# A change to a kernel

A Trainium2 kernel in raw Bass. Each change is traced through the code before it is run; then its result is given, and at the end why.

## The inputs

The reference program's inputs, by name, type and shape:

~~~text
x: float32 [4096, 128]
adj: float32 [4096, 4096]
L0_gnn_context: float32 [4096, 256]
L0_gnn_W_common: float32 [128, 256]
L0_gnn_w_left: float32 [128]
L0_gnn_b_left: float32 []
L0_gnn_w_right: float32 [128]
L0_gnn_b_right: float32 []
L0_ffn_Wr: float32 [128, 8]
L0_ffn_br: float32 [8]
L0_ffn_ln_g: float32 [8, 128]
L0_ffn_ln_b: float32 [8, 128]
L0_ffn_W1: float32 [8, 128, 512]
L0_ffn_b1: float32 [8, 512]
L0_ffn_W2: float32 [8, 512, 128]
L0_ffn_b2: float32 [8, 128]
~~~

## The kernel

This version passes the check below. Parts that the changes do not touch are left out, as marked.

~~~python
import concourse.bass as bass
from concourse import mybir
from contextlib import ExitStack
FP32 = mybir.dt.float32
FP32R = mybir.dt.float32r
U32 = mybir.dt.uint32
ALU = mybir.AluOpType
BF16 = mybir.dt.bfloat16
I32 = mybir.dt.int32
U8 = mybir.dt.uint8
ACT = mybir.ActivationFunctionType
AX_X = mybir.AxisListType.X
P = 128
N = 4096
D = 128
T = N // P
KC = 256 // P
IT = 4
G = T // IT
GI = IT * P
JC = 512
C = N // JC
JB = JC // P
RING = 4
NB = N // P
E = 8
H = 512
HB = H // P
DA = D + 1
# ... lines 30 to 36 stand in the diff
EARLY_TESTS = 1
TEST_AHEAD = 3
W1_GROUP = 3
PW = D + 2
TR = 2 * P
REGION = N + TR
NT = 2 * N // TR + E - 1
EARLY = 16
OPENED = 32
LATE = 2 * E
UNROLL = 8
LAST = (NT - 1) // UNROLL
XS = 4
PADS = E * REGION
SPARE = NT - 2 * N // TR
class Count:
    def __init__(self, engine, sem):
        self.engine, self.sem, self.base, self.n = engine, sem, 0, 0
    def __call__(self, instruction):
        instruction.then_inc(self.sem, 1)
        self.n += 1
        self.wait()
    def mark(self, instruction):
        instruction.then_inc(self.sem, 1)
        self.n += 1
    def wait(self, but=0):
        self.engine.wait_ge(self.sem, self.base + self.n - but)
    def enter(self, i, per_step):
        self.outside, self.per_step = self.base + self.n, per_step
        self.base, self.n = self.outside + i * per_step, 0
    def leave(self, steps):
        assert self.n == self.per_step, (self.n, self.per_step)
        self.base, self.n = self.outside + steps * self.per_step, 0
def build(nc, x, adj, context, W_common, w_left, b_left, w_right, b_right,
          Wr, br, ln_g, ln_b, W1, b1, W2, b2, out):
    ctx = ExitStack()
    with ctx:
        def sb(name, shape, dt=FP32):
            return ctx.enter_context(nc.sbuf_tensor(name, shape, dt))
        def sem(name):
            return ctx.enter_context(nc.semaphore(name))
# ... lines 78 to 81 left out
        xt = sb("x_rows", [P, T, D])
        xh_all = sb("x_norm_aug", [P, T, DA + 1])
# ... lines 84 to 87 left out
        ctx_sb = wide[:, :].rearrange("p (t k) -> p t k", t=T)
# ... lines 89 to 100 left out
        before = sb("before", [P, P], BF16)
        wc_sb = sb("w_common", [P, KC * P])
        wlr = sb("w_left_right", [P, 2])
# ... lines 104 to 108 left out
        lr = sb("left_right", [P, 2, T])
        rmax = sb("r_max", [P, 6])
        wv = sb("right_weight", [P, T])
        lR = sb("left_plus_R", [P, T])
        stats = sb("stats", [P, T, 6])
        ms = sb("mean_scratch", [P, 8, T])
        half = sb("minus_half", [P, T])
        quarter_d, inverse_d, eps = (sb(n, [P, XT]) for n in ("quarter_d", "inverse_d", "eps"))
# ... lines 117 to 139 left out
        dest = sb("dest", [P, T, 2])
# ... lines 141 to 146 left out
        counts = sb("late_counts", [P, 2, LATE])
        past = sb("tiles_past", [P, LATE])
        upto = sb("up_to", [P, LATE, LATE])
        sums_upto = sb("counts_up_to", [P, LATE, LATE])
        tiles_i = sb("tiles_per_expert_int", [P, 2, E], I32)
        kk = sb("tile_numbers", [P, NT])
        cmp = sb("tile_past_expert", [P, 2, LATE * (NT - EARLY)])
        tab = sb("tile_table", [P, 4, NT])
        table = sb("tile_table_int", [P, 2, NT], I32)
        pad_at = sb("pad_rows", [P, E], I32)
        dq = sb("tile_dest", [P, UNROLL, 2], U32)
        gq = sb("tile_gate", [P, UNROLL, 2])
        yo = sb("y_out", [P, UNROLL, 2, D])
        w1_hi = sb("w1_high", [P, E * H])
        taken = sb("tiles_taken_early", [P, 2, E])
        with ExitStack() as graph_layer:
            ring = graph_layer.enter_context(nc.sbuf_tensor("adj_ring", [P, RING, IT, JC], FP32))
        w1e = sb("w1_of_tile", [P, 2, 2, H], FP32R)
        hT = sb("hidden_T", [P, 2, HB, TR])
        xs = sb("tile_rows", [P, XS, 2, PW])
        yb = sb("y_biased", [P, 2, 2, D])
        xT_hi = sb("tile_T_high", [P, 2, TR], FP32R)
        xT_lo = sb("tile_T_low", [P, 2, TR], FP32R)
        sb("rest_of_ring", [P, RING * IT * JC - 2 * 2 * H - 2 * HB * TR - XS * 2 * PW - 2 * 2 * TR - 2 * 2 * D])
        QT = T // 4
        flat_xh = xh_all[:].rearrange("p t d -> p (t d)")
        flat_masks = mring[:].rearrange("p a b c -> p (a b c)").bitcast(FP32)
        flat_ring = ring[:].rearrange("p a b c -> p (a b c)")
        res = [flat[:, n * 2 * QT * D:(n + 1) * 2 * QT * D].rearrange("p (k t d) -> p k t d", k=2, t=QT)
               for flat, n in ((flat_xh, 0), (flat_xh, 1), (flat_masks, 0), (flat_ring, 0))]
        ps = ctx.enter_context(nc.psum_tensor("psum", [P, 8, 512], FP32))
# ... lines 178 to 184 stand in the diff
        adj_ld = [sem(f"adj_loaded{k}") for k in range(RING)]
        consts, rows_sb = sem("consts_ready"), sem("folded_rows_sb")
        dve_own, act_own, pool_own, pool_held = sem("dve_own"), sem("act_own"), sem("pool_own"), sem("pool_held")
        folded, folded_sb = sem("folded"), sem("folded_sb")
        ctxT_ps, ctxT_sb, ctxT_used = sem("ctxT_ps"), sem("ctxT_sb"), sem("ctxT_used")
        rowmax, maxes_ps, allmax, v_ready, beta_in, beta_ok = (
            sem(n) for n in ("rowmax", "row_maxima_everywhere", "allmax", "v_ready", "beta_in", "beta_row_ok"))
        brow_ps, left_out, left_in = sem("brow_ps"), sem("left_rows_out"), sem("left_row_in")
        var_ready, rstd_ready = sem("var_ready"), sem("rstd_ready")
        tested_first, tested, turned, masked, p_free = (
            sem(n) for n in ("first_adj_tested", "adj_tested", "adj_turned", "masked", "p_free"))
        sums_free, first_sums = sem("sums_free"), sem("first_sums_done")
        y_ready, yT_ps, yT_sb, lg_ps, lg_in, lg_exp = (sem(n) for n in ("y_ready", "yT_ps", "yT_sb", "lg_ps", "lg_in", "lg_exp"))
        rden_ok, relu_ok, x_new, stats_ok, norm_ok = (sem(n) for n in ("rden_ok", "relu_ok", "x_new", "stats_ok", "norm_ok"))
        xn_ready, pay_ready, either_ok, rank_ps, slot_ok, scattered = (sem(n) for n in ("xn_ready", "pay_ready", "either_ok", "rank_ps", "slot_ok", "scattered"))
        lnb_ps, bias_ready, table_ok, pads_out = sem("lnb_ps"), sem("bias_ready"), sem("table_ok"), sem("pads_out")
        xs_ld = [sem(f"rows_loaded{k}") for k in range(XS)]
        x_turned, xT_sb = sem("x_turned"), sem("xT_sb")
        w1_high, w1_split, x_low = sem("w1_high"), sem("w1_split"), sem("x_low")
        w1_there, last_var = sem("w1_there"), sem("last_var")
        w1_scaled, pads_known = sem("w1_scaled"), sem("pads_known")
        early_out = sem("early_rows_out")
        x_stats, x_norm_ok, xh_first, xh_ok = sem("x_stats"), sem("x_norm_ok"), sem("xh_first"), sem("xh_ok")
        h_ps, h_gelu, spares_set, spares_out = sem("h_ps"), sem("h_gelu"), sem("spares_set"), sem("spares_out")
        y_ps, y_added, y_gated, row_info = sem("y_ps"), sem("y_added"), sem("y_gated"), sem("row_info")
        sent = [sem(f"result_sent{k}") for k in range(UNROLL)]
        PIECES = ((0, 0, QT), (1, 0, QT), (2, 0, QT), (3, 0, QT // 2), (3, QT // 2, QT))
        res_ld, summed, stored = [sem(f"results_loaded{k}") for k in range(len(PIECES))], sem("summed"), sem("stored")
        adj_v = adj.rearrange("(g p i) (c j) -> g c p i j", p=P, i=IT, j=JC)
        out_v = out.rearrange("(g p i) d -> p g (i d)", p=P, i=IT)
# ... lines 215 to 219 left out
            else:
                engine.wait_ge(tested, n - EARLY_TESTS + 1)
        def by_group(rows):
            return rows.rearrange("p (g i) d -> p g (i d)", i=IT)
        def steps(engine, body, before):
            for k in range(EARLY):
                for serve in before.get(k, ()):
                    serve()
                body(k // UNROLL, k % UNROLL)
            for serve in before.get(EARLY, ()):
                serve()
            with engine.Fori(EARLY // UNROLL, LAST) as h:
                for q in range(UNROLL):
                    body(h, q)
            for q in range(NT - UNROLL * LAST):
                for serve in before.get(UNROLL * LAST + q, ()):
                    serve()
                body(LAST, q)
        def shifted(h, q, d):
            return h + (q + d) // UNROLL, (q + d) % UNROLL
        def exists(h, q):
            return not (isinstance(h, int) and not 0 <= UNROLL * h + q < NT)
        block = ctx.enter_context(nc.Block())
        @block.sync
        def _(sp):
            def load(n):
                sp.dma_start(ring[:, n % RING], adj_v[n // C, n % C]).then_inc(adj_ld[n % RING], 16)
            def context_in(k):
                at = slice(CT * k, CT * (k + 1))
                sp.dma_start(by_group(ctx_sb[:, at]), context_v[:, k * CT // IT:(k + 1) * CT // IT]).then_inc(ld_ctx[k], 16)
# ... lines 250 to 255 stand in the diff
            for k in range(4, 8):
                context_in(k)
            load(0)
            load(1)
            x_in(1)
            load(2)
            load(3)
            def lefts_out(k):
                if k:
                    sp.wait_ge(lefts, k)
                else:
                    sp.wait_ge(beta_in, 1)
                sp.dma_start(left_rows.rearrange("(g p i) -> p g i", p=P, i=IT)[:, 2 * k:2 * k + 2],
                             lR[:, XT * k:XT * (k + 1)].rearrange("p (g i) -> p g i", i=IT)).then_inc(left_out, 16)
            def left_row_in(g):
                sp.wait_ge(left_out, 16 * (g // 2 + 1))
                if g >= 2:
                    sp.wait_ge(beta_ok, g)
                sp.dma_start(left_row[:], left_rows[g * GI:(g + 1) * GI].rearrange("(a j) -> a j", a=1).broadcast_to([P, GI])).then_inc(left_in, 16)
            for n in range(RING, G * C):
                if n == RING + 3:
                    lefts_out(0)
                if n == RING + 5:
                    left_row_in(1)
                if n % (2 * C) == 2 * C - 1 and n < 6 * C:
                    lefts_out((n + 1) // (2 * C))
                if n % C == 1 and n > C + 1:
                    left_row_in(n // C)
                if n == RING:
                    x_in(2)
                if n == RING + 2:
                    x_in(3)
                if n == 2 * C:
                    sp.wait_ge(spares_set, 1)
                    sp.dma_start(routed_rows[PADS:PADS + SPARE * TR].rearrange("(j p) w -> p j w", p=P), padt[:, 0:2 * SPARE]).then_inc(spares_out, 16)
                if n == 3 * C:
                    sp.wait_ge(ctxT_ps, PAIRS)
                    sp.wait_ge(lefts, 1)
                    sp.dma_start(w1.rearrange("p (e h) -> p e h", e=E), W1.rearrange("e d h -> d e h")).then_inc(ld_w1, 16)
                if n == 5 * C:
                    sp.wait_ge(lefts, 3)
                    sp.dma_start(w2.rearrange("p (e k d) -> p e k d", e=E, k=HB), W2.rearrange("e (k p) d -> p e k d", p=P)).then_inc(ld_w2, 16)
                wait_tested(sp, n - RING)
                load(n)
            def pads(e0, e1):
                sp.wait_ge(pads_known, 1)
                for e in range(e0, e1):
                    at = sp.value_load(pad_at[0:1, e:e + 1], min_val=e * REGION, max_val=e * REGION + N)
                    sp.dma_start(routed_rows[bass.ds(at, TR)].rearrange("(a p) w -> p a w", p=P), padt[:, 2 * e:2 * e + 2]).then_inc(pads_out, 16)
            def all_rows_out():
                sp.wait_ge(pads_out, 16 * E)
                sp.wait_ge(table_ok, 2)
                sp.wait_ge(scattered, 16 * 2 * T)
            wait_tested(sp, G * C - 1)
            sp.wait_ge(early_out, 1)
            sp.wait_ge(table_ok, 1)
            def rows_in(h, q):
                if not (isinstance(h, int) and UNROLL * h + q < XS):
                    sp.wait_ge(row_info, UNROLL * h + (q + 1 - XS))
                at = sp.value_load(table[0:1, 1, bass.ds(UNROLL * h + q, 1)], min_val=0, max_val=PADS + (SPARE - 1) * TR)
                sp.dma_start(xs[:, q % XS], routed_rows[bass.ds(at, TR)].rearrange("(a p) w -> p a w", p=P)).then_inc(xs_ld[q % XS], 16)
            steps(sp, rows_in, {12: (lambda: pads(0, 3),), 13: (lambda: pads(3, 6),), 14: (lambda: pads(6, E),),
                                EARLY: (all_rows_out,)})
            def piece_in(n):
                k, t0, t1 = PIECES[n]
                for o in range(2):
                    sp.dma_start(res[k][:, o, t0:t1],
                                 results[o * N:(o + 1) * N].rearrange("(p t) d -> p t d", p=P)[:, QT * k + t0:QT * k + t1]).then_inc(res_ld[n], 16)
            def piece_out(n):
                k, t0, t1 = PIECES[n]
                sp.wait_ge(summed, n + 1)
                sp.dma_start(out_v[:, (QT * k + t0) // IT:(QT * k + t1) // IT], by_group(res[k][:, 0, t0:t1])).then_inc(stored, 16)
            for q in range(UNROLL):
                sp.wait_ge(sent[q], 32 * (OPENED // UNROLL))
# ... lines 330 to 332 left out
            for q in range(UNROLL):
                sp.wait_ge(sent[q], 32 * ((NT - q + UNROLL - 1) // UNROLL))
# ... lines 335 to 338 left out
            sp.wait_ge(stored, 16 * len(PIECES))
        @block.gpsimd
        def _(pool):
# ... lines 342 to 357 left out
            nc.gpsimd.iota(dest[:], pattern=[[1, T], [N, 2]], base=0, channel_multiplier=T,
# ... lines 359 to 381 left out
            def x_moments(k):
                pool.wait_ge(x_stats, k + 1)
                at = slice(XT * k, XT * (k + 1))
                moments([stats[:, at, n] for n in range(6)], [ms[:, n, at] for n in range(8)], XT, x_norm_ok, 2 * k - 2,
                        xh[:, at, D])
            pool.wait_ge(consts, 3)
            pool.wait_ge(var_ready, 1)
            nc.gpsimd.tensor_tensor(ms[:, 5, 0:XT], ms[:, 4, 0:XT], half[:, 0:XT], ALU.pow).then_inc(rstd_ready, 1)
# ... lines 390 to 410 left out
            def post(g):
# ... lines 412 to 425 left out
                if g == G - 2:
# ... lines 427 to 432 left out
            def low_w1(e):
                at = slice(e * H, (e + 1) * H)
                pool.wait_ge(w1_high, e + 1)
                nc.gpsimd.tensor_tensor(w1[:, at], w1[:, at], w1_hi[:, at], ALU.subtract).then_inc(w1_split, 1)
# ... lines 437 to 446 left out
            pool.dma_start(b2_row[:], b2.rearrange("(a e) d -> a (e d)", a=1).broadcast_to([P, E * D])).then_inc(ld_bias, 16)
            for g in range(G - 1):
                post(g)
            for i in range(3):
                scatter(G - 2, i)
            last_power(0)
            scatter(G - 2, 3)
            ROWS_AT = 4
            def second_power():
                pool.wait_ge(scattered, 16 * 2 * IT * (G - 1))
                last_power(1)
            def last_rows():
                destinations(G - 1, G - 1 + ROWS_AT)
                for i in range(IT):
                    scatter(G - 1, i)
            def send(h, q):
                pool.wait_ge(y_gated, UNROLL * h + (q + 1))
                carry_wait(UNROLL * h + (q + G - (1 if isinstance(h, int) and UNROLL * h + q < ROWS_AT else 0)))
                for a in range(2):
                    pool.indirect_dma_start(out=results, out_offset=bass.IndirectOffsetOnAxis(ap=dq[:, q, a:a + 1], axis=0),
                                            in_=yo[:, q, a], in_offset=None).then_inc(sent[q], 16)
            steps(pool, send, {1: (second_power,), ROWS_AT: (last_rows,)})
        @block.scalar
        def _(act):
            own = Count(act, act_own)
            def test(n):
                act.wait_ge(adj_ld[n % RING], 16 * (n // RING + 1))
                if n >= RING:
                    act.wait_ge(turned, n - RING + 1)
                for k in range(2):
# ... lines 477 to 485 stand in the diff
            nc.scalar.activation(wrows[:, 1], ps[:, 4, 0:KC * P], ACT.Copy).then_inc(rows_sb, 1)
            for n in range(PAIRS):
                act.wait_ge(ctxT_ps, n + 1)
                if n >= 2:
                    act.wait_ge(ctxT_used, n - 1)
                nc.scalar.activation(ctxT[:, n % 2], ps[:, 5 + n % 2], ACT.Copy).then_inc(ctxT_sb, 1)
            act.wait_ge(folded, 3)
            nc.scalar.activation(wrows[:, 0], ps[:, 2, 0:KC * P], ACT.Copy).then_inc(rows_sb, 1)
            act.wait_ge(allmax, 1)
            nc.scalar.activation(xh[:, :, D], lr[:, 1], ACT.Exp, bias=rmax[:, 3:4], scale=SLOPE).then_inc(v_ready, 1)
            nc.scalar.activation(wv[:], lr[:, 1], ACT.Exp, bias=rmax[:, 2:3], scale=1.0 - SLOPE).then_inc(v_ready, 1)
            def beta_exp(g):
                if g == 0:
                    act.wait_ge(brow_ps, 1)
                    row = ps[:, BETA]
                else:
                    act.wait_ge(left_in, 16 * g)
                    row = left_row[:].rearrange("p (q i) -> p i q", i=IT)
                if g >= 2:
                    act.wait_ge(masked, (g - 1) * NB)
                nc.scalar.activation(beta_row[:, g % 2], row, ACT.Exp, scale=SLOPE - 1.0).then_inc(beta_ok, 1)
            def save_sums(g):
                for k, (s, n) in enumerate(((first_sums, g + 1), (p_free, (g + 1) * NB))):
                    act.wait_ge(s, n)
                    nc.scalar.activation(gsum[:, 2 * k:2 * k + 2].rearrange("p b d -> p (b d)"),
                                         ps[:, SUMS + k, 0:2 * DA], ACT.Copy).then_inc(sums_free, 1)
            def post_relu(g):
                act.wait_ge(rden_ok, g + 1)
                for i in range(IT):
                    last = nc.scalar.activation(y1[:, i], gsum[:, i, 0:D], ACT.Relu, scale=rden[:, i:i + 1])
# ... lines 516 to 535 left out
            def normal_x(k):
                act.wait_ge(x_norm_ok, 2 * k)
                for t in range(XT * k, XT * (k + 1)):
                    nc.scalar.activation(xh[:, t, 0:D], xt[:, t], ACT.Identity, scale=ms[:, 6, t:t + 1], bias=ms[:, 7, t:t + 1]).then_inc(xh_ok, 1)
            def scale_w1(e):
                act.wait_ge(lnb_ps, e + 1)
                at = slice(e * H, (e + 1) * H)
                nc.scalar.activation(w1[:, at], w1[:, at], ACT.Copy, scale=gcol[:, e:e + 1]).then_inc(w1_scaled, 1)
            def high_w1(e):
                act.wait_ge(w1_scaled, e + 1)
                at = slice(e * H, (e + 1) * H)
                nc.scalar.activation(w1_hi[:, at].bitcast(FP32R), w1[:, at], ACT.Copy).then_inc(w1_high, 1)
# ... lines 548 to 567 left out
            def group(g):
                for c in range(C):
                    if g * C + c + TEST_AHEAD < G * C:
# ... lines 571 to 573 left out
                    if g == G - 1 and c == 7:
# ... lines 575 to 577 left out
                    if c == 6 and g < G - 1:
# ... lines 579 to 584 left out
            for g in range(1, G):
# ... lines 586 to 608 left out
            save_sums(G - 1)
# ... lines 610 to 616 left out
            between = {4: (lambda: post_T(G - 1),),
                      6: (lambda: post_exp(G - 1),),
# ... lines 619 to 622 left out
        def _(dve):
# ... lines 624 to 627 left out
                own.mark(nc.vector.tensor_tensor(m[0], v[1], v[4], ALU.add))
                own.mark(nc.vector.tensor_tensor(m[1], v[1], v[4], ALU.subtract))
                own(nc.vector.tensor_tensor(m[2], v[2], v[5], ALU.add))
                own.mark(nc.vector.tensor_scalar(m[3], m[0], 0.5, None, ALU.mult))
                own(nc.vector.tensor_tensor(m[5], m[1], m[1], ALU.mult))
                own(nc.vector.scalar_tensor_tensor(m[0], m[5], D / 4.0, m[2], ALU.mult, ALU.add))
                nc.vector.tensor_scalar(m[4], m[0], 1.0 / D, EPS, ALU.mult, ALU.add).then_inc(var_ready, 1)
            dve.wait_ge(folded, 2)
            nc.vector.tensor_copy(wck[:].rearrange("p k o -> p (k o)"), ps[:, 1, 0:2 * KC]).then_inc(folded_sb, 1)
            def stats_of(t):
                dve.wait_ge(ld_x[t // XT], 16)
                for t in range(t, t + XT // 2):
                    own.mark(nc.vector.bn_stats(stats[:, t], xt[:, t]))
                if (t + 1) % XT == 0:
                    own.wait()
                    nc.vector.memset(hold[:], 0.0).then_inc(x_stats, 1)
            def first_normal():
                dve.wait_ge(rstd_ready, 1)
                dve.wait_ge(v_ready, 1)
                own(nc.vector.tensor_tensor(ms[:, 6, 0:XT], ms[:, 5, 0:XT], xh[:, 0:XT, D], ALU.mult))
            def normal(t):
                nc.vector.tensor_scalar(xh[:, t, 0:D], xt[:, t], ms[:, 3, t:t + 1], ms[:, 6, t:t + 1],
                                        ALU.subtract, ALU.mult).then_inc(xh_first, 1)
            def test(n):
                dve.wait_ge(adj_ld[n % RING], 16 * (n // RING + 1))
                for k in range(2):
                    at = slice(k * IT // 2, (k + 1) * IT // 2)
                    ins = nc.vector.tensor_scalar(mring[:, n % RING, at], ring[:, n % RING, at], 0.0, None, ALU.is_gt)
                ins.then_inc(tested_first, 1)
            def dot(t, o):
                own.mark(nc.vector.scalar_tensor_tensor(junk[:, t % 2], ctx_sb[:, t], 1.0, wrows[:, o], ALU.mult, ALU.mult,
# ... lines 659 to 674 stand in the diff
                if t % CT == 0:
                    dve.wait_ge(ld_ctx[t // CT], 16)
                dot(t, 1)
            dve.wait_ge(ctxT_used, PAIRS)
            own.mark(nc.vector.tensor_copy(lr[:, 1, 0:2 * PAIRS],
                                           ps[:, 0, 0:4 * PAIRS].rearrange("p (t o) -> p o t", o=2)[:, 1]))
            dve.wait_ge(ld_biases, 2 * 16)
            own.mark(nc.vector.tensor_tensor(rmax[:, 5:6], blr[:, 0:1], blr[:, 1:2], ALU.add))
            own.wait()
            nc.vector.tensor_reduce(rmax[:, 0:1], lr[:, 1], AX_X, ALU.max).then_inc(rowmax, 1)
            dve.wait_ge(maxes_ps, 1)
            own(nc.vector.tensor_reduce(rmax[:, 1:2], ps[:, MAXES, 0:P], AX_X, ALU.max))
            own.mark(nc.vector.tensor_scalar(rmax[:, 3:4], rmax[:, 1:2], -SLOPE, None, ALU.mult))
            own.mark(nc.vector.tensor_tensor(rmax[:, 4:5], rmax[:, 1:2], rmax[:, 5:6], ALU.add))
            nc.vector.tensor_scalar(rmax[:, 2:3], rmax[:, 1:2], SLOPE - 1.0, None, ALU.mult).then_inc(allmax, 1)
            own.wait()
            nc.vector.tensor_scalar(lR[:, 0:2 * PAIRS], ps[:, 0, 0:4 * PAIRS].rearrange("p (t o) -> p o t", o=2)[:, 0],
                                    rmax[:, 4:5], 0.0, ALU.add, ALU.max).then_inc(beta_in, 1)
            test(0)
            first_normal()
            def post_sums(g):
                dve.wait_ge(sums_free, 2 * g + 2)
                nc.vector.reciprocal(rden[:], gsum[:, :, D]).then_inc(rden_ok, 1)
            def post_stats_of(g, k, i):
                if i == 0:
                    dve.wait_ge(y_ready if k else x_new, g + 1)
                    nc.vector.memset(hold[:], 0.0)
                for n in (i, i + 1):
                    ins = nc.vector.bn_stats(post_stats[:, k, n], y1[:, n] if k else xt[:, IT * g + n])
                    own.mark(ins)
                if i == 2:
# ... lines 706 to 744 left out
            def fold_b1(e):
                dve.wait_ge(lnb_ps, e + 2)
                at = slice(e * HB, (e + 2) * HB)
                nc.vector.tensor_tensor(b1c[:, at], b1c[:, at], ps[:, BETA, at], ALU.add).then_inc(bias_ready, 1)
            def last_relu():
                dve.wait_ge(rden_ok, G)
                dve.wait_ge(xn_ready, G - 1)
                dve.wait_ge(x_new, G - 1)
                dve.wait_ge(yT_ps, G - 1)
# ... lines 754 to 756 left out
            def last_x():
                own.wait()
                rows = slice(IT * (G - 1), IT * G)
                nc.vector.tensor_tensor(xt[:, rows], xt[:, rows], y1[:], ALU.add).then_inc(x_new, 1)
            def last_norm():
                own.wait()
                for i in range(IT):
                    last = nc.vector.tensor_scalar(y1[:, i], xt[:, IT * (G - 1) + i], pm[:, 0, 6, i:i + 1], pm[:, 0, 7, i:i + 1],
# ... lines 765 to 832 left out
                    own.mark(nc.vector.tensor_reduce(tab[:, k, 0:n], cmp_of(k, m, n).rearrange("p e n -> p n e"), AX_X, ALU.add))
            def fill_table(k0, n, expert):
                own.wait()
                own.mark(nc.vector.scalar_tensor_tensor(tab[:, 2, 0:n], kk[:, 0:n], float(TR), tab[:, 1, 0:n], ALU.mult, ALU.add))
                own.mark(nc.vector.tensor_scalar(table[:, 0, k0:k0 + n], tab[:, expert, 0:n], float(E - 1), None, ALU.min))
            def fill_early():
                own.wait()
                nc.vector.tensor_copy(table[:, 1, 0:EARLY], tab[:, 2, 0:EARLY]).then_inc(table_ok, 1)
            early_table = {1: count_rows, 2: lambda: count_tiles(0), 3: shift_tiles, 5: lambda: tiles_to(full[:, 0]),
                           6: lambda: up_to(full[:, 0], E), 7: lambda: sum_up_to(full[:, 1], E), 8: skip_of_early,
                           9: lambda: compare_tiles(full[:, 1], E, EARLY), 10: lambda: compare_skips(full[:, 2], E, EARLY),
                           11: lambda: sum_compared(E, EARLY), 14: lambda: fill_table(0, EARLY, 0), 15: fill_early,
                           16: lambda: count_tiles(TR - 1), 17: shift_tiles, 18: lambda: tiles_to(bounds[:, E:2 * E]),
                           21: early_left, 26: early_left_too, 28: take_early}
            services = {4: post_sums,
                        12: lambda g: post_stats_of(g, 0, 0), 13: lambda g: post_stats_of(g, 0, 2),
                        19: lambda g: post_stats_of(g, 1, 0), 20: lambda g: post_stats_of(g, 1, 2),
                        22: post_logits, 23: post_top, 24: post_which, 25: post_chosen,
                        29: post_slots, 30: post_gates, 31: post_slots_out}
            LN_STATS = {0: 8, 1: 12, 6: 16, 7: 20, 12: 24, 13: 28}
            def turned_mask(b):
                return ps[:, TURN + b // JB % RING].bitcast(U8).rearrange("p (i k) -> p k i", k=JB)[:, b % JB]
            LEFT_AT = (1, 5, 7, 9, 14, 16, 17, 21)
            def group(g):
                for b in range(NB):
                    B = g * NB + b
                    if g == 0:
                        if b < XT:
                            normal(b)
                        if b in LN_STATS:
                            stats_of(LN_STATS[b])
# ... lines 864 to 871 stand in the diff
                        early_table[b]()
                    if b == 28 and 0 <= g - W1_GROUP < E // 2:
                        fold_b1(2 * (g - W1_GROUP))
                    if b % JB == 0:
                        dve.wait_ge(turned, B // JB + 1)
                    if b == 0:
                        dve.wait_ge(beta_ok, g + 1)
                    if B >= DEEP:
                        dve.wait_ge(p_free, B + 1 - DEEP)
                    nc.vector.scalar_tensor_tensor(pbuf[:, b % DEEP], beta_row[:, g % 2], wv[:, b:b + 1],
                                                   turned_mask(b), ALU.max, ALU.mult).then_inc(masked, 1)
                    if g == G - 1 and b == 29:
                        first_w1()
            dve.wait_ge(v_ready, 2)
            def count_last():
                own.wait()
                nc.vector.tensor_copy(pad_at[:], carry[:]).then_inc(pads_known, 1)
                count_rows()
                count_tiles(TR - 1)
                shift_tiles()
                tiles_to(bounds[:, 2 * E:3 * E])
            def late_counts():
                own.wait()
                own.mark(nc.vector.scalar_tensor_tensor(starts[:].rearrange("p (k e) -> p k e", k=3),
                                                        bounds[:].rearrange("p (k e) -> p k e", k=3), float(TR),
                                                        region0[:].unsqueeze(1).broadcast_to([P, 3, E]), ALU.mult, ALU.add))
                own.mark(nc.vector.tensor_tensor(counts[:, 0], bounds[:, E:3 * E], bounds[:, 0:2 * E], ALU.subtract))
                up_to(counts[:, 0], LATE)
                own.mark(nc.vector.tensor_tensor(counts[:, 1, 0:LATE - 1], starts[:, 1:LATE], starts[:, E:3 * E - 1], ALU.subtract))
                own.mark(nc.vector.tensor_scalar(counts[:, 1, LATE - 1:LATE], starts[:, 3 * E - 1:3 * E], -1.0, float(PADS), ALU.mult, ALU.add))
                sum_up_to(past[:], LATE)
# ... lines 903 to 937 left out
            def first_w1():
                wait_tested(dve, G * C - 1)
# ... lines 940 to 942 left out
            for g in range(G):
# ... lines 944 to 949 left out
            post_sums(G - 1)
            low_part(0, 1)
            last_relu()
            last_x()
            def step(h, q):
                info(h, q)
                if exists(h, q - 1):
                    out_y(*shifted(h, q, -1))
                if exists(h, q + 2):
                    fetch_w1(*shifted(h, q, 2))
                    low_part(*shifted(h, q, 2))
            def serve(*at):
                return [lambda b=b: services[b](G - 1) for b in at]
            between = {1: (lambda: post_moments(G - 1, 0),), 2: (lambda: post_bias(G - 1, 0), last_norm),
                       3: (lambda: post_moments(G - 1, 1),), 5: serve(22, 23, 24, 25), 6: (lambda: post_bias(G - 1, 1), last_tokens),
                       7: (*serve(29, 30, 31), last_tokens_too), 8: (count_last,),
                       9: (late_counts,), 10: (compare_last,), 11: (sum_last,), 12: (fill_last,),
                      NT - 2: (lambda: add_pair(0),), NT - 1: (lambda: add_rows(0),)}
            def add_pair(n):
                k, t0, t1 = PIECES[n]
                dve.wait_ge(res_ld[n], 32)
                own.mark(nc.vector.tensor_tensor(res[k][:, 0, t0:t1], res[k][:, 0, t0:t1], res[k][:, 1, t0:t1], ALU.add))
            def add_rows(n):
                k, t0, t1 = PIECES[n]
                own.wait()
                nc.vector.tensor_tensor(res[k][:, 0, t0:t1], res[k][:, 0, t0:t1], xt[:, QT * k + t0:QT * k + t1], ALU.add).then_inc(summed, 1)
            steps(dve, step, between)
            out_y(LAST, NT - UNROLL * LAST - 1)
            for n in range(1, len(PIECES)):
                add_pair(n)
# ... lines 980 to 994 stand in the diff
                pe.wait_ge(ctxT_sb, n + 1)
                for i in range(2):
                    for k in range(KC):
                        last = nc.tensor.matmul(ps[:, 0, 2 * (2 * n + i):2 * (2 * n + i) + 2],
                                                ctxT[:, n % 2, (2 * i + k) * P:(2 * i + k + 1) * P], wck[:, k],
                                                start=(k == 0), stop=(k == KC - 1))
                last.then_inc(ctxT_used, 1)
            for n in range(PAIRS):
                if n % 2 == 0:
                    pe.wait_ge(ld_ctx[2 * n // CT], 16)
                if n >= 2:
                    pe.wait_ge(ctxT_sb, n - 1)
                for i in range(2):
                    for k in range(KC):
                        last = nc.tensor.transpose(ps[:, 5 + n % 2, (2 * i + k) * P:(2 * i + k + 1) * P],
                                                   ctx_sb[:, 2 * n + i, k * P:(k + 1) * P], ident[:])
                last.then_inc(ctxT_ps, 1)
# ... lines 1012 to 1017 stand in the diff
                    last = nc.tensor.transpose(ps[:, BETA, i * P:(i + 1) * P],
                                               lR[:, g * IT + i:g * IT + i + 1].broadcast_to([P, P]), ident[:])
                last.then_inc(brow_ps, 1)
            def turn(n):
                wait_tested(pe, n)
                if n >= RING:
                    pe.wait_ge(masked, (n - RING + 1) * JB)
                for i in range(IT):
                    last = nc.tensor.transpose(ps[:, TURN + n % RING, i * P:(i + 1) * P],
                                               mring[:, n % RING, i].bitcast(FP32), ident[:])
                last.then_inc(turned, 1)
            def add_up(g, b):
                pe.wait_ge(masked, g * NB + (b + 1))
                if g == 0:
                    if b < XT:
                        pe.wait_ge(xh_first, b + 1)
                    else:
                        pe.wait_ge(xh_ok, b - XT + 1)
                for i in range(IT):
                    if b == 0 and i % 2 == 0 and g:
                        pe.wait_ge(sums_free, 2 * (g - 1) + (i // 2 + 1))
                    at = ps[:, SUMS + i // 2, (i % 2) * DA:(i % 2 + 1) * DA]
                    last = nc.tensor.matmul(at, pbuf[:, b % DEEP, i * P:(i + 1) * P], xh[:, b],
                                            start=(b == 0 and i % 2 == 0), stop=(b == NB - 1), skip_group_check=True)
                    if b == NB - 1 and i == 1:
                        last.then_inc(first_sums, 1)
                last.then_inc(p_free, 1)
            def post_T(g):
                pe.wait_ge(y_ready, g + 1)
                for i in range(IT):
# ... lines 1048 to 1054 left out
            def post_ranks(g):
                pe.wait_ge(either_ok, g + 1)
                at = ps[:, Y_T, 64:64 + (IT + 1) * E]
                nc.tensor.matmul(at[:, 0:IT * E], before[:], either[:].rearrange("p i e -> p (i e)"), start=True, stop=False,
                                 skip_group_check=True)
                for k in range(1, IT + 1):
                    last = nc.tensor.matmul(at[:, k * E:(IT + 1) * E], onesb[:], either[:, 0:IT + 1 - k].rearrange("p i e -> p (i e)"),
                                            start=False, stop=(k == IT), skip_group_check=True)
                last.then_inc(rank_ps, 1)
            def fold(e):
                if e == 0:
                    pe.wait_ge(ld_w1, 16)
                    pe.wait_ge(ln_cols_ok, 1)
                elif e % 2 == 0:
                    pe.wait_ge(bias_ready, e // 2)
                for j in range(HB):
                    last = nc.tensor.matmul(ps[:, BETA, e * HB + j:e * HB + j + 1],
                                            w1[:, e * H + j * P:e * H + (j + 1) * P], bcol[:, e:e + 1], start=True, stop=True)
                last.then_inc(lnb_ps, 1)
            def rows_T(h, q):
                pe.wait_ge(xs_ld[q % XS], 16 * (UNROLL // XS) * h + 16 * (q // XS + 1))
                if not (isinstance(h, int) and UNROLL * h + q < 1):
                    pe.wait_ge(x_low, UNROLL * h + q)
                for a in range(2):
                    last = nc.tensor.transpose(ps[:, psX, a * P:(a + 1) * P], xs[:, q % XS, a, 0:D], ident[:])
                last.then_inc(x_turned, 1)
            def up(h, q):
                pe.wait_ge(w1_there, UNROLL * h + (q + 1))
                pe.wait_ge(x_low, UNROLL * h + (q + 1))
                if not (isinstance(h, int) and UNROLL * h + q < 2):
                    pe.wait_ge(h_gelu, UNROLL * h + (q - 1))
                if isinstance(h, int) and UNROLL * h + q == 1:
                    pe.wait_ge(sums_free, 2 * G)
                for j in range(HB):
                    at = ps[:, psH + 2 * ((q + 1) % 2) + j // 2, (j % 2) * TR:(j % 2 + 1) * TR]
                    for n, (part, rows) in enumerate(((0, xT_hi), (0, xT_lo), (1, xT_hi))):
                        last = nc.tensor.matmul(at, w1e[:, q % 2, part, j * P:(j + 1) * P], rows[:, q % 2],
                                                start=(n == 0), stop=(n == 2))
# ... lines 1093 to 1101 stand in the diff
                        if b == 18:
                            post_logits(g - 1)
                        if b == 26:
                            post_ranks(g - 1)
                    if g == 2 and b == 2:
                        pe.wait_ge(beta_ok, 1)
                        pe.wait_ge(ld_ln_rows, 3 * 16)
                        rows = 2 * E + E * HB
                        nc.tensor.transpose(ps[:, BETA, 0:rows], ln_rows[:], ident[0:rows, 0:rows]).then_inc(ln_cols_ps, 1)
                    if b in (21, 22) and 0 <= g - W1_GROUP < E // 2:
                        fold(2 * (g - W1_GROUP) + b - 21)
                    if g == G - 1 and b == 29:
                        rows_T(0, 0)
# ... lines 1115 to 1121 stand in the diff
            def down(h, q):
                e = pe.value_load(table[0:1, 0, bass.ds(UNROLL * h + q, 1)], min_val=0, max_val=E - 1)
                pe.wait_ge(h_gelu, UNROLL * h + (q + 1))
                if not (isinstance(h, int) and UNROLL * h + q < 2):
                    pe.wait_ge(y_added, UNROLL * h + (q - 1))
                for a in range(2):
                    for j in range(HB):
                        last = nc.tensor.matmul(ps[:, psY[q % 2], a * D:(a + 1) * D], hT[:, q % 2, j, a * P:(a + 1) * P],
                                                w2[:, bass.ds(e * H + j * D, D)], start=(j == 0), stop=(j == HB - 1))
                last.then_inc(y_ps, 1)
            pe.wait_ge(ld_w2, 16)
            pe.wait_ge(table_ok, 1)
            rows_T(0, 1)
            up(0, 0)
            def step(h, q):
                if exists(h, q + 2):
                    rows_T(*shifted(h, q, 2))
                if exists(h, q + 1):
                    up(*shifted(h, q, 1))
                down(h, q)
            between = {3: (lambda: post_T(G - 1),), 4: (lambda: post_logits(G - 1),), 6: (lambda: post_ranks(G - 1),),
                      EARLY - 1: (lambda: pe.wait_ge(table_ok, 2),)}
            steps(pe, step, between)
_INS = ['x', 'adj', 'L0_gnn_context', 'L0_gnn_W_common', 'L0_gnn_w_left', 'L0_gnn_b_left', 'L0_gnn_w_right',
        'L0_gnn_b_right', 'L0_ffn_Wr', 'L0_ffn_br', 'L0_ffn_ln_g', 'L0_ffn_ln_b', 'L0_ffn_W1', 'L0_ffn_b1',
        'L0_ffn_W2', 'L0_ffn_b2']
def kernel(**inputs):
    import numpy as np
    import concourse.bacc as bacc
    from concourse.bass_utils import run_bass_kernel_spmd
    nc = bacc.Bacc("TRN2", target_bir_lowering=False, num_devices=1)
# ... lines 1153 to 1163 left out
~~~

## The check

Each version is built for the chip and then run in the instruction-level simulator with its race detector on. The run must end, and the outputs must be finite and agree with the reference within bounds. A version can fail by a data race, a semaphore race, a deadlock, NaN or inf, wrong values, a read of memory that it has not written, or a refusal by the build. The simulator fills memory that was never written with NaN and refuses most reads of bytes that still belong to an earlier tile.

## Change 1, to the kernel above

~~~diff
--- before.py
+++ after.py
@@ -30,7 +30,7 @@
 SLOPE = 0.2
 EPS = 1e-5
 CT = 4
-PAIRS = 4
+PAIRS = 6
 XT = 8
 DEEP = 4
 AHEAD = 4
@@ -178,7 +178,7 @@
         SUMS, TURN, Y_T, BETA = 0, 2, 6, 7
         MAXES = TURN + 1
         psH, psX, psY = 0, 4, (5, 7)
-        ld_small, ld_x, ld_w1, ld_w2 = sem("ld_small"), [sem(f"ld_x{k}") for k in range(T // XT)], sem("ld_w1"), sem("ld_w2")
+        ld_small, ld_left, ld_x, ld_w1, ld_w2 = sem("ld_small"), sem("ld_w_left"), [sem(f"ld_x{k}") for k in range(T // XT)], sem("ld_w1"), sem("ld_w2")
         ld_ctx = [sem(f"ld_ctx{k}") for k in range(T // CT)]
         ld_bias, ld_biases, ld_ln_rows = sem("ld_bias"), sem("ld_left_right_bias"), sem("ld_ln_rows")
         ln_cols_ps, ln_cols_ok, lefts = sem("ln_cols_ps"), sem("ln_cols_ok"), sem("lefts_done")
@@ -250,6 +250,7 @@
             def x_in(k):
                 at = slice(XT * k, XT * (k + 1))
                 sp.dma_start(by_group(xt[:, at]), x_v[:, k * XT // IT:(k + 1) * XT // IT]).then_inc(ld_x[k], 16)
+            sp.dma_start(wc_sb[:], W_common).then_inc(ld_small, 16)
             for k in range(4):
                 context_in(k)
             x_in(0)
@@ -477,9 +478,8 @@
                     at = slice(k * IT // 2, (k + 1) * IT // 2)
                     last = nc.scalar.activation(mring[:, n % RING, at], ring[:, n % RING, at], ACT.Sign)
                 last.then_inc(tested, 1)
-            act.dma_start(wc_sb[:], W_common).then_inc(ld_small, 16)
-            for col, w in ((1, w_right), (0, w_left)):
-                act.dma_start(wlr[:, col:col + 1], w.rearrange("(h o) -> h o", o=1)).then_inc(ld_small, 16)
+            act.dma_start(wlr[:, 1:2], w_right.rearrange("(h o) -> h o", o=1)).then_inc(ld_small, 16)
+            act.dma_start(wlr[:, 0:1], w_left.rearrange("(h o) -> h o", o=1)).then_inc(ld_left, 16)
             for col, b in ((0, b_left), (1, b_right)):
                 act.dma_start(blr[:, col:col + 1], b.rearrange("(a o) -> a o", a=1).broadcast_to([P, 1])).then_inc(ld_biases, 16)
             act.wait_ge(folded, 1)
@@ -659,16 +659,16 @@
                                                         accum_out=lr[:, o, t:t + 1]))
                 own.wait(1)
             def left_of(t):
-                if t == XT:
+                if t == 2 * PAIRS:
                     dve.wait_ge(rows_sb, 2)
                 dot(t, 0)
                 if t % XT == XT - 1:
-                    at = slice(t + 1 - XT, t + 1)
+                    at = slice(max(2 * PAIRS, t + 1 - XT), t + 1)
                     own.wait()
                     nc.vector.tensor_scalar(lR[:, at], lr[:, 0, at], rmax[:, 4:5], 0.0, ALU.add, ALU.max).then_inc(lefts, 1)
             dve.wait_ge(rows_sb, 1)
             for t in range(2 * PAIRS, T):
-                if t == 20:
+                if t == 16:
                     stats_of(0)
                     stats_of(XT // 2)
                     centre(0, XT)
@@ -864,8 +864,8 @@
                     elif b in services:
                         services[b](g - 1)
                     if g < 3 and (b >= 16 if g == 0 else b in LEFT_AT):
-                        if g == 0 and b % 2 == 0:
-                            left_of(XT + (b - 16) // 2)
+                        if g == 0 and b % 4 == 2:
+                            left_of(2 * PAIRS + (b - 18) // 4)
                         if g:
                             left_of(XT * (g + 1) + LEFT_AT.index(b))
                     if g == G - 1 and b in early_table:
@@ -980,15 +980,15 @@
                 add_rows(n)
         @block.tensor
         def _(pe):
-            pe.wait_ge(ld_small, 3 * 16)
+            pe.wait_ge(ld_small, 2 * 16)
             def folded_row(o):
                 nc.tensor.matmul(ps[:, 2 + 2 * o, 0:KC * P], wlr[:, o:o + 1].broadcast_to([P, P]), wc_sb[:],
                                  start=True, stop=True).then_inc(folded, 1)
             folded_row(1)
+            pe.wait_ge(ld_left, 16)
             for k in range(KC):
                 last = nc.tensor.matmul(ps[:, 1, 2 * k:2 * k + 2], wc_sb[:, k * P:(k + 1) * P], wlr[:], start=True, stop=True)
             last.then_inc(folded, 1)
-            folded_row(0)
             pe.wait_ge(folded_sb, 1)
             pe.wait_ge(consts, 2)
             def context_dot(n):
@@ -1012,6 +1012,7 @@
                 if n:
                     context_dot(n - 1)
             context_dot(PAIRS - 1)
+            folded_row(0)
             def beta_rows(g):
                 pe.wait_ge(beta_in, 1)
                 for i in range(IT):
@@ -1093,9 +1094,11 @@
                 last.then_inc(h_ps, 1)
             def group(g):
                 for b in range(NB):
-                    if (b + AHEAD) % JB == 0 and g * NB + b + AHEAD < G * NB:
+                    if (b + AHEAD) % JB == 0 and 0 < g * NB + b < G * NB - AHEAD:
                         turn((g * NB + b + AHEAD) // JB)
                     add_up(g, b)
+                    if g == 0 and b == 1:
+                        turn(1)
                     if g:
                         if b == 16:
                             post_T(g - 1)
@@ -1115,7 +1118,6 @@
             pe.wait_ge(rowmax, 1)
             nc.tensor.transpose(ps[:, MAXES, 0:P], rmax[:, 0:1].broadcast_to([P, P]), ident[:]).then_inc(maxes_ps, 1)
             beta_rows(0)
-            pe.wait_ge(rows_sb, 2)
             turn(0)
             for g in range(G):
                 group(g)
~~~

### Trace

1. The hunks, in order.
- `PAIRS` goes 4 → 6: tiles 0..11 go through the PE, using bank 0 columns 0:24, banks 5 and 6, and `ctxT`.
- New semaphore `ld_left`.
- The `W_common` load moves from the ACT queue to the head of the SP queue and still increments `ld_small`.
- The `w_right` load keeps `ld_small`; the `w_left` load takes `ld_left`.
- `left_of` starts at 12, waits on `rows_sb` there, and its first slice is clipped. `stats_of(0)` moves from t=20 to t=16.
- Left dots of group 0 run at b=18,22,26,30.
- PE waits `ld_small` 32, then `ld_left` 16; `folded_row(0)` (bank 2) moves after `context_dot(PAIRS - 1)`.
- `turn(1)` moves from before `add_up(0, 0)` to after `add_up(0, 1)`.
- `pe.wait_ge(rows_sb, 2)` before `turn(0)` is removed.

2. `PAIRS` = 6 on the PE. Loads are awaited at n=0,2,4: `ld_ctx[2 * n // CT]` gives 0,1,2, which cover tiles 0..3, 4..7 and 8..11. Pair 5 reads tiles 10 and 11, inside `ld_ctx[2]`. Banks 5 + n%2 alternate; n≥2 waits `ctxT_sb` ≥ n-1, so n=2 waits for the copy of pair 0 and n=5 for pair 3. ACT waits `ctxT_used` ≥ n-1 before it rewrites `ctxT[:, n % 2]`. Both loops balance at 6. `context_dot(5)` writes bank 0 columns 20:24, and DVE reads 0:24 after `ctxT_used` 6.

3. Right dots. DVE runs t=12..31 and copies 0..11 from bank 0, so `lr[:, 1]` is whole before `rowmax`. `t == 16` falls in the range, and `stats_of` waits on `ld_x[0]`, whose load SP issues without a wait before it.

4. Left dots. `lR[:, 0:12]` comes from bank 0. In group 0, b=18 gives t=12, b=22 gives 13, b=26 gives 14, b=30 gives 15. At t=15 the slice is max(12, 8)..16, so 12:16, and `lefts` becomes 1. Group 1 gives t=16..23 (slice 16:24, `lefts` 2) and group 2 gives 24..31 (`lefts` 3). All 32 columns are covered. Does `lefts_out(1)` read columns 8:12 too soon? SP has passed `wait_ge(beta_in, 1)` in `lefts_out(0)` at n=7, and that increment sits on the instruction that writes 0:12. The W1 load waits for `lefts` 1 and `ctxT_ps` 6, after the last left dot of tiles 12..15.

5. Small loads. `ld_small` now gets 16 from SP (`wc_sb`) and 16 from ACT (`wlr[:, 1:2]`). The PE waits for the full total of 32, so no partial count can stand for one of them. `folded_row(1)` reads only `wlr[:, 1:2]` and `wc_sb`. The two-column read of `wlr[:]` follows `pe.wait_ge(ld_left, 16)`. The `w_left` DMA may land during `folded_row(1)`, but in the other column.

6. The `folded` counts: `folded_row(1)` makes 1, the wck group makes 2, the moved `folded_row(0)` makes 3. ACT waits 1, then serves six pairs, then waits 3. DVE waits 2 before copying bank 1. PE reaches `folded_row(0)` after `ctxT_sb` 6, and ACT supplies that before it waits for 3. There is no cycle.

7. `turn(1)`. At g=0, b=0 the condition `0 < g * NB + b` is false; after `add_up(0, 1)` the call is made. `add_up(0, 1)` needs `masked` 2, which needs only `turned` 1. DVE's `turned` 2 wait comes at b=4. b=4 then calls `turn(2)`, b=8 `turn(3)`; the last call is at flat index 1020 before: 1020 < 1024 - 4 is false, and 1016 gives turn(255). Those numbers assume 32 groups; with G=8 the total is 256, and the last call is b=248, (252)//4 = 63 = G*C - 1. `turn(1)` writes bank 3, shared with MAXES; DVE's read of it precedes `masked` in its waited chain. This move closes.

8. The removed `rows_sb` wait. What did it protect? `folded_row(0)` writes `ps[:, 2 + 2 * o, 0:KC * P]` with o=0: bank 2, columns 0:256. ACT reads it in `nc.scalar.activation(wrows[:, 0], ps[:, 2, 0:KC * P], ACT.Copy).then_inc(rows_sb, 1)`, the second `rows_sb` increment. `turn(0)` writes `ps[:, TURN + n % RING, ...]`, TURN = 2, so bank 2, all 512 columns. The PE write must come after the ACT read.

9. Is another path left from that ACT read to `turn(0)`? PE after `folded_row(0)` waits `rowmax` 1, `beta_in` 1, and then `wait_tested(pe, 0)`. The first branch of `wait_tested` is left out; the name and DVE's increment point to `tested_first`. The `else` form at n=0 would wait for 0 and order nothing.
- `rowmax` is DVE: before it DVE waits `folded` 2, `rows_sb` 1 only, `ld_ctx`, `ld_x`, `ctxT_used` 6, and `ld_biases`. The latest ACT work behind these is ctxT copy 5, ahead of the `wrows[:, 0]` copy in ACT's order.
- `beta_in` adds `maxes_ps`, from the PE.
- `tested_first` comes from DVE `test(0)`, which waits `adj_ld[0]`. It stands before `first_normal()`, where `v_ready` 1, the first wait on ACT work later than the copy, appears.
- DVE's `rows_sb` 2 wait has moved into `left_of(12)` at b=18 of group 0, far after.
- `xh_first` and `masked` in `add_up` come after `turn(0)`.

10. So nothing orders ACT's read of bank 2 with the PE's write of it. ACT may be waiting on `folded` 3 while DVE finishes dots, maxima and test. Usually twenty DVE dots give ACT time, so the values may well be right, but time is not an order. The Trainium skill's PSUM page asks for semaphore guards by bank and quadrant, since two engines there at once raise `PSUM_COLLISION`. The missing edge exists on every schedule.

11. Remaining places: bank 4 (`turn(2)`) against the `wrows[:, 1]` copy is ordered by `rows_sb` 1 through DVE to `masked`. Bank 5 (`turn(3)`) follows ctxT copy 4 through `ctxT_sb` 6, which the PE waited for. Only bank 2 is open.

12. Weighing. Loads, counts, indices and the delayed turn all hold. The one fault is the deleted wait, leaving the ACT copy of bank 2 and `turn(0)` unordered; a race detector would report it. The forecast is a data race, the doubt being whether unseen lines give an edge.

Verdict before the run: it fails with a data race (chance of passing: 14 in 100).

### Result

The version failed with a data race.

~~~text
PsumBankConflict: PSUM bank conflict (core 0): PE WRITE(psum) and the earlier Activation READ(psum) both use PSUM bank 2, partitions 0-31, and nothing orders them: the earlier instruction is Activation instruction #12 and engine PE is only synchronized with Activation instructions through #11.
Prior Instruction I-1904 : ACT Activation wait:S[folded]>=3 out=[dt.float32@w_folded_rows_set:[[512, 128], [1, 256]]] in=[dt.float32@psum_set+1024:[[4096, 128], [1, 256]], 0, 1, 0] func=ActivationFunctionType.Copy  update:S[folded_rows_sb]++1
Current Instruction I-6824 :  PE Matmult wait:S[first_adj_tested]>=1 out=[dt.float32@psum_set+1024:[[4096, 128], [1, 128]]] in=[dt.float32@ident_set:[[128, 128], [1, 128]], dt.float32@mask_ring_set:[[2048, 128], [1, 128]]] start_tensor_calc=True stop_tensor_calc=True is_transpose=True tile_size=(128, 128) tile_position=(0, 0) 
~~~

## Trying a fix

Steps 8 to 10 found it. Activation #12, the `wrows[:, 0]` copy waiting `folded` ≥ 3, reads bank 2; the PE write is the first transpose of `turn(0)`, waiting only `first_adj_tested` ≥ 1, with PE synchronized through #11. The removed `pe.wait_ge(rows_sb, 2)` before `turn(0)` must return.

~~~diff
--- before.py
+++ after.py
@@ -1119,4 +1119,5 @@
             nc.tensor.transpose(ps[:, MAXES, 0:P], rmax[:, 0:1].broadcast_to([P, P]), ident[:]).then_inc(maxes_ps, 1)
             beta_rows(0)
+            pe.wait_ge(rows_sb, 2)
             turn(0)
             for g in range(G):
~~~

`rows_sb` reaches 2 only when the bank 2 copy completes, so the PE write follows the read. The copy needs `folded` 3, which the PE gives before this wait, and ACT reaches it without `turned`, so no cycle arises. No count changes. The remaining risk is a second fault hidden by the first, in the later left dots, `turn(1)` or left-out lines; the trace's other steps found those places ordered. Chance of passing: 88 in 100.

The patched version passed the check.

The run confirms that the restored wait closes the reported race and uncovers no second fault in the simulator; the patched version was not run on a chip. It cures the fault: `rows_sb` 2 marks completion of the copy itself. It gives up the change's deletion of this wait, and nothing else. The trace could not find the left-out lines ordered, as the try put it; for them there is only the passing run.

## Why change 1 failed

Accesses of two engines to one PSUM bank and quadrant must be ordered by semaphores, directly or through a chain of waits; the Trainium skill's PSUM page asks for such a guard, and the check reports its absence. Before the change, `pe.wait_ge(rows_sb, 2)` made the PE wait for the copy's own completion.

On a chip nothing holds the transpose back. An overlap raises `PSUM_COLLISION` with wrong reads, and a late copy would read mask data. DVE's dots and reductions make that late case rare (not run).

The trace in hindsight. The forecast was right. Steps 8 and 9 decided it: the bank shared by the `wrows[:, 0]` copy and `turn(0)`, then the search through DVE's waits for another edge.

Recounted, step 7 has false figures: "1016 gives turn(255)" assumes 32 groups. G is 32 / 4 = 8, so the limit is 256 - 4 = 252, and flat index 248 gives `turn(63)`. The step itself put this right.

Step 10 is wrong that ACT may still be waiting on `folded` 3 while DVE finishes the test. DVE passes `maxes_ps` before `test(0)`, and the PE completes `folded_row(0)` before that transpose, so the count is already given. ACT's copy may still be unfinished, and the race stands.

Step 9 leaned on the left-out first branch of `wait_tested`, guessed from its name. The message settles it with `wait:S[first_adj_tested]>=1`. The patched version, which differs from the failing one only in the restored wait, bears out the closures of steps 2 to 7 in the simulator, taken together.

To carry over. When a change deletes a wait on an engine's PSUM read, find the next access of that bank and quadrant by each other engine, reads included, and check that some wait before it still depends on that read. A dependence on the reading engine's preceding instruction does not cover it.
